# A change to a kernel

A Trainium2 kernel in raw Bass. Each change is traced through the code before it is run; then its result is given, and at the end why.

## The inputs

The reference program's inputs, by name, type and shape:

~~~text
x: float32 [4, 96, 56, 56]
L0_conv_w_qkv: float32 [144, 96]
L0_conv_w_proj: float32 [96, 48]
L0_conv_b_proj: float32 [96]
L1_conv_w_in: float32 [384, 96]
L1_conv_conv_w: float32 [192, 1, 3, 3]
L1_conv_conv_b: float32 [192]
L1_conv_x_proj_weight: float32 [8, 38, 192]
L1_conv_dt_projs_weight: float32 [8, 192, 6]
L1_conv_dt_projs_bias: float32 [8, 192]
L1_conv_A_logs: float32 [1536, 16]
L1_conv_Ds: float32 [1536]
L1_conv_ln_w: float32 [192]
L1_conv_ln_b: float32 [192]
L1_conv_w_out: float32 [96, 192]
L2_conv_w1: float32 [192, 96]
L2_conv_b1: float32 [192]
L2_conv_w2: float32 [96, 192]
L2_conv_b2: float32 [96]
L2_conv_ln_w: float32 [96]
L2_conv_ln_b: float32 [96]
L3_conv_in_proj_w: float32 [384, 96]
L3_conv_conv_w: float32 [192, 1, 3, 3]
L3_conv_conv_b: float32 [192]
L3_conv_x_proj_w: float32 [4, 38, 192]
L3_conv_dt_proj_w: float32 [4, 192, 6]
L3_conv_dt_proj_b: float32 [4, 192]
L3_conv_A_log: float32 [4, 192, 16]
L3_conv_Ds: float32 [4, 192]
L3_conv_ln_g: float32 [192]
L3_conv_ln_b: float32 [192]
L3_conv_c1_w: float32 [384, 192, 1, 1]
L3_conv_c1_b: float32 [384]
L3_conv_bn1_g: float32 [384]
L3_conv_bn1_b: float32 [384]
L3_conv_bn1_m: float32 [384]
L3_conv_bn1_v: float32 [384]
L3_conv_c2_w: float32 [384, 1, 3, 3]
L3_conv_c2_b: float32 [384]
L3_conv_bn2_g: float32 [384]
L3_conv_bn2_b: float32 [384]
L3_conv_bn2_m: float32 [384]
L3_conv_bn2_v: float32 [384]
L3_conv_c3_w: float32 [96, 384, 1, 1]
L3_conv_c3_b: float32 [96]
L3_conv_se1_w: float32 [48, 96]
L3_conv_se1_b: float32 [48]
L3_conv_se2_w: float32 [96, 48]
L3_conv_se2_b: float32 [96]
~~~

## The kernel

This version passes the check below. Parts that the changes do not touch are left out, as marked.

~~~python
from contextlib import ExitStack
import numpy as np
import concourse.bass as bass
from concourse import mybir
F32 = mybir.dt.float32
BF16 = mybir.dt.bfloat16
ALU = mybir.AluOpType
ACT = mybir.ActivationFunctionType
AX = mybir.AxisListType
H = W = 56
L = H * W
T = 448
NT = L // T
C = 96
NI = 4
class Chip:
    def __init__(self, nc, ctx, D):
        self.nc, self.D, self.names = nc, D, 0
        self.PS = ctx.enter_context(nc.psum_tensor("PS", [128, 8, 512], F32))
    def sb(self, ctx, name, shape, dt=F32):
        self.names += 1
        return ctx.enter_context(self.nc.sbuf_tensor(f"{name}_{self.names}", shape, dt))
    def sem(self, ctx, name):
        self.names += 1
        return ctx.enter_context(self.nc.semaphore(f"{name}_{self.names}"))
# ... lines 26 to 49 left out
def view(t, off, dims, parts=None):
    base = t[:] if not isinstance(t, bass.AP) else t
    p = list(base.ap[0])
    if parts is not None:
        p[1] = parts
    return bass.AP(base.tensor, base.offset + off, [p] + [list(d) for d in dims])
def rows8(ap):
    return ap.rearrange("p (a b) -> p a b", b=56)
class Norm:
    def __init__(self, chip, sems, K, small, bank):
        self.PS, self.K, self.small = chip.PS, K, small
# ... lines 61 to 73 left out
    def dve(self, e, k, x):
        if k:
            e.wait_ge(self.dv, 5 * k)
        e.reduce_sum(self.s, x, axis=AX.X).then_inc(self.dv, 1)
# ... lines 78 to 80 left out
        e.tensor_scalar(x, x, self.m, None, ALU.subtract).then_inc(self.dv, 1)
        e.wait_ge(self.ac, 2 * k + 2)
        e.reciprocal(self.s, self.r).then_inc(self.dv, 1)
        e.wait_ge(self.dv, 5 * k + 4)
        e.tensor_scalar(x, x, self.s, None, ALU.mult).then_inc(self.dv, 1)
def prologue(chip, ctx, D):
# ... lines 87 to 92 stand in the diff
    with ExitStack() as c2:
        sems = Sems(chip, c2)
        ld = sems("const_ld")
        wide = chip.sb(c2, "selw", [C, 16, 128])
        def sp(e):
            for name in ("ident", "gn", "blk", "mean96"):
# ... lines 99 to 101 left out
        def dve(e):
            e.memset(K["ones"][:], 1.0)
            e.memset(K["eps5"][:], 1e-5)
            e.memset(K["one"][:], 1.0)
            e.memset(K["mone"][:], -1.0)
# ... lines 107 to 112 stand in the diff
        chip.stage(none, none, dve, none, sp)
        sems.zero()
    return K
KT = [(t * 128, min(128, L - t * 128)) for t in range(25)]
NG, NS = 3 * NI, 13 * NT
NQ, NPR = 4, 5
PREP = 8 + 2 * NT + 25
def slot_tiles(pi):
    return range(2 * pi, min(2 * pi + 2, 25))
def max_units(at):
    return range(at * 175 // NS, (at + 1) * 175 // NS)
def prep_items(at):
    return [f for f in range(PREP) if 3 * f // 2 + 1 == at]
def finish_item(at):
    if 35 <= at < 35 + 2 * NT:
        return ("scale" if (at - 35) % 2 == 0 else "add"), (at - 35) // 2
    return {9: ("out", 0), 22: ("recip", 0)}.get(at, (None, 0))
def bank7_uses():
    n = {}
    def use(*key):
        n[key] = len(n)
    def prep(b, f):
        if f == 1 or f == 4:
            use("norm", b, f)
        elif f >= 8 and f < 8 + 2 * NT and f % 2 == 0:
            use("qk", b, (f - 8) // 2)
        elif f >= 8 + 2 * NT:
            use("v", b, f - 8 - 2 * NT)
    for f in range(PREP):
        prep(0, f)
    for i in range(7):
        use("rows", 0, i)
    last = None
    for g in range(NG):
        b, h = divmod(g, 3)
        for at in range(NS):
            if last is not None:
                use("comb", *last)
                last = None
            m = g * NS + at - 3
            if m >= 0 and m % 13 == 12:
                last = divmod(m // 13, NT)
            what, qc = finish_item(at)
            if g and what == "add":
                use("add", g - 1, qc)
# ... lines 158 to 160 left out
        if g + 1 < NG:
            for i in range(7):
                use("rows", g + 1, i)
    use("comb", NG - 1, NT - 1)
    for qc in range(NT):
        use("add", NG - 1, qc)
    return n
def attention(chip, K, D, src, dst, scr):
    PS = chip.PS
    scale = float(C) ** -0.5
    B7 = bank7_uses()
    with ExitStack() as ctx:
# ... lines 173 to 179 left out
        Q = [sb(f"Q{h}", [99, L], BF16) for h in range(NQ)]
        KK = [sb(f"K{h}", [99, L], BF16) for h in range(NQ)]
# ... lines 182 to 193 left out
        sems = Sems(chip, ctx)
# ... lines 195 to 200 left out
        stack_ld = [sems("stack_ld") for _ in range(NQ)]
# ... lines 202 to 208 left out
        def pe(e):
# ... lines 210 to 254 left out
            def pv(m):
                g, at = divmod(m, NS)
                qc, pi = divmod(at, 13)
                b, h = divmod(g, 3)
                if at == 0 and h == 0:
                    e.wait_ge(b7_free, B7["v", b, 24] + 1)
                e.wait_ge(s_exp, m + 1)
                if pi == 0 and m:
                    e.wait_ge(o_out, g * NT + qc)
                for i, t in enumerate(slot_tiles(pi)):
                    kn, j = KT[t][1], t % 4
                    a = e.matmul(PS[32 * j:32 * j + 32, 4, 0:T], V[0:kn, b % 2, t, h, :], Pr[0:kn, m % NPR, i, :],
                                 start=(t < 4), stop=(t > 20))
                a.then_inc(pv_done, 1)
# ... lines 269 to 272 left out
            def add(g, qc):
                e.wait_ge(scaled, g * NT + qc + 1)
                e.wait_ge(b7_free, B7["add", g, qc])
# ... lines 276 to 283 left out
            last = None
            for g in range(NG):
                b, h = divmod(g, 3)
                s = g % NQ
# ... lines 288 to 290 left out
                for at in range(NS):
                    qc, pi = divmod(at, 13)
# ... lines 293 to 296 left out
                    for i, t in enumerate(slot_tiles(pi)):
                        if i and units:
                            maximum(g + 1, units.pop(0))
                        k0, kn = KT[t]
                        a = e.matmul(PS[0:kn, 2 * (n % 2) + i, 0:T], KK[s][0:99, k0:k0 + kn],
                                     Q[s][0:99, qc * T:qc * T + T], start=True, stop=True)
                    a.then_inc(s_mm, 1)
                    if last is not None:
                        combine(*last)
                        last = None
                    if n >= 3:
                        pv(n - 3)
                        if (n - 3) % 13 == 12:
                            last = divmod((n - 3) // 13, NT)
                    what, fq = finish_item(at)
                    if g and what == "add":
                        add(g - 1, fq)
                    for u in units:
                        maximum(g + 1, u)
                    if h == 1 and b + 1 < NI:
                        for f in prep_items(at):
                            prep(b + 1, f)
# ... lines 319 to 321 left out
            for m in range(NG * NS - 3, NG * NS):
                pv(m)
            combine(NG - 1, NT - 1)
            for qc in range(NT):
                add(NG - 1, qc)
        def act(e):
            def prep(b, f):
                if f == 3:
                    e.wait_ge(gn_dve, 4 * b + 2)
                    if b:
                        for g in range(3 * b - 3, 3 * b):
                            e.wait_ge(stack_ld[g % NQ], stacked(g))
                    e.activation(parts[0][:], xg[:], ACT.Square, accum_out=v_).then_inc(gn_act, 1)
                elif f == 4:
                    e.wait_ge(b7_full, B7["norm", b, 4] + 1)
                    e.activation(r_, pm, ACT.Sqrt, bias=K["eps5"][0:C, :]).then_inc(b7_free, 1)
                elif 8 <= f < 8 + 2 * NT:
                    t = (f - 8) // 2
                    cols = slice(t * T, t * T + T)
                    if f % 2 == 0:
                        e.wait_ge(b7_full, B7["qk", b, t] + 1)
                        e.activation(parts[0][:, cols], PS[0:C, 7, 0:T], ACT.Copy).then_inc(qk_hi, 1)
                    else:
                        e.wait_ge(b7_free, B7["qk", b, t] + 1)
                        e.activation(parts[1][:, cols], rem[:, t % 2, :], ACT.Copy).then_inc(qk_mid, 1)
                elif f >= 8 + 2 * NT:
# ... lines 348 to 354 left out
                    e.activation(V[0:kn, b % 2, t, :, 0:16], PS[0:kn, 7, 0:48].rearrange("p (h d) -> p h d", h=3),
                                 ACT.Copy).then_inc(b7_free, 1)
            def rows(g, i):
# ... lines 358 to 360 left out
                e.activation(Q[g % NQ][96:99, q0:q0 + n], PS[0:3, 7, 0:n], ACT.Copy).then_inc(b7_free, 1)
            def out(m):
                g, qc = divmod(m // 13, NT)
                e.wait_ge(pv_done, m + 1)
                if g or qc >= 2:
                    back = divmod(g * NT + qc - 2, NT)
                    e.wait_ge(b7_full, B7["comb", back[0], back[1]] + 1)
                e.activation(ev[:, qc % 2, :], PS[:, 4, 0:T], ACT.Copy).then_inc(o_out, 1)
            def combine(g, qc):
# ... lines 370 to 372 left out
                e.activation(ost[:, g % 2, qc * T:qc * T + T], PS[0:32, 7, 0:T], ACT.Copy).then_inc(b7_free, 1)
# ... lines 374 to 377 left out
            last = None
            for g in range(NG):
                b, h = divmod(g, 3)
                for at in range(NS):
# ... lines 382 to 385 left out
                    if n >= NPR:
                        e.wait_ge(pv_done, n - NPR + 1)
                    e.activation(Pr[0:kn, n % NPR, 0:nt, :], PS[0:kn, 2 * (n % 2):2 * (n % 2) + nt, 0:T], ACT.Exp,
                                 scale=scale).then_inc(s_exp, 1)
                    if last is not None:
                        combine(*last)
                        last = None
                    if n >= 3 and (n - 3) % 13 == 12:
                        out(n - 3)
                        last = divmod((n - 3) // 13, NT)
# ... lines 396 to 403 left out
        def dve(e):
            def prep(b, f):
                x = xg[:]
                if f == 0:
                    e.wait_ge(xg_ld, 16 * (b + 1))
                    e.reduce_sum(s_, x, axis=AX.X).then_inc(gn_dve, 1)
# ... lines 410 to 412 left out
                elif f == 2:
                    e.wait_ge(b7_free, B7["norm", b, 1] + 1)
                    e.tensor_scalar(x, x, m_, None, ALU.subtract).then_inc(gn_dve, 1)
# ... lines 416 to 418 left out
                elif f == 6:
                    e.wait_ge(gn_dve, 4 * b + 3)
                    e.tensor_scalar(x, x, s_, None, ALU.mult).then_inc(gn_dve, 1)
                elif 8 <= f < 8 + 2 * NT:
                    t = (f - 8) // 2
                    cols = slice(t * T, t * T + T)
                    if f % 2 == 0:
                        e.wait_ge(qk_hi, NT * b + t + 1)
                        e.tensor_tensor(rem[:, t % 2, :], PS[0:C, 7, 0:T], parts[0][:, cols],
                                        ALU.subtract).then_inc(b7_free, 1)
                    else:
                        e.wait_ge(qk_mid, NT * b + t + 1)
                        e.tensor_tensor(parts[2][:, cols], rem[:, t % 2, :], parts[1][:, cols],
                                        ALU.subtract).then_inc(qk_low, 1)
            def maximum(g, u):
# ... lines 434 to 436 left out
                e.tensor_reduce(mx[0:qn, t, i:i + 1], PS[0:qn, 5 + n % 2, 0:T], AX.X, ALU.max).then_inc(mx_red, 1)
            def negative(g):
                steps = 5 * g
                e.wait_ge(mx_red, 175 * (g + 1))
                e.tensor_reduce(mr[:], mx[:], AX.X, ALU.max).then_inc(summed, 1)
                e.wait_ge(summed, steps + 1)
                e.tensor_scalar(mr[:], mr[:], -1.0, None, ALU.mult).then_inc(summed, 1)
# ... lines 444 to 448 left out
                e.tensor_tensor(mr2[:], mr[:], nm[:, :, 0], ALU.subtract).then_inc(summed, 1)
# ... lines 450 to 452 left out
                e.tensor_tensor(nm[:, :, 2], mr2[:], nm[:, :, 1], ALU.subtract).then_inc(neg, 1)
            def finish(g, what, qc):
# ... lines 455 to 459 left out
                elif what == "scale":
                    e.wait_ge(recip_in, 16 * (g + 1))
                    if g or qc >= 2:
                        back = divmod(g * NT + qc - 2, NT)
                        e.wait_ge(b7_full, B7["add", back[0], back[1]] + 1)
                    e.tensor_tensor(oh[:, qc % 2, :], ost[0:16, g % 2, cols], rb[:, cols], ALU.mult).then_inc(scaled, 1)
                elif what == "add":
                    x = xres[:, b % 2, cols]
                    e.wait_ge(b7_full, B7["add", g, qc] + 1)
                    if h == 0:
                        e.wait_ge(x_ld[b % 2], 16 * (b // 2 + 1))
                        e.scalar_tensor_tensor(out=x, in0=PS[0:C, 7, 0:T], scalar=bp[:], in1=x, op0=ALU.add,
                                               op1=ALU.add).then_inc(b7_free, 1)
                    else:
                        e.wait_ge(b7_free, B7["add", g - 1, qc] + 1)
                        e.tensor_tensor(x, PS[0:C, 7, 0:T], x, ALU.add).then_inc(b7_free, 1)
# ... lines 476 to 508 left out
        def sp(e):
# ... lines 510 to 517 left out
            def stack(g):
# ... lines 519 to 522 left out
                if g >= NQ:
                    e.wait_ge(s_mm, NS * (g - NQ + 1))
# ... lines 525 to 528 left out
            def finish(g, what, qc):
# ... lines 530 to 538 left out
                elif what == "recip":
# ... lines 540 to 545 left out
                elif what == "add" and h == 2:
                    cols = slice(qc * T, qc * T + T)
                    e.wait_ge(b7_free, B7["add", g, qc] + 1)
# ... lines 549 to 555 left out
            for g in range(NG):
                b, h = divmod(g, 3)
# ... lines 558 to 572 left out
            for qc in range(NT):
                finish(NG - 1, "add", qc)
# ... lines 575 to 579 left out
def pieces(order, j, w):
    j8 = 8 * j
    if order == 0:
        return [(j8 * w, [[w, 8], [1, 56]], 0, [[56, 8], [1, 56]])]
    if order == 1:
        return [(j8, [[1, 8], [w, 56]], 0, [[56, 8], [1, 56]])]
    step, n1 = (w + 1, 56 - j8) if order == 2 else (w - 1, j8 + 1)
    wrap = -56 if order == 2 else 56
    out = [(j8, [[1, 8], [step, n1]], 0, [[56, 8], [1, n1]])]
    if n1 < 56:
        out.append((j8 + wrap + n1 * step, [[1, 8], [step, 56 - n1]], n1, [[56, 8], [1, 56 - n1]]))
# ... lines 591 to 596 stand in the diff
L1 = Layer("l1", False, [(0, False), (1, False), (0, True), (1, True), (2, False), (3, False), (2, True), (3, True)], 64, 8)
L3 = Layer("l3", True, [(0, False), (0, True), (1, False), (1, True)], 56, 0)
VT = [(0, 1, 2, 3, 5), (0, 1, 2, 3, 5), (0, 1, 3, 5)]
def edges(e, pad, done):
    e.memset(view(pad, 0, [[58 * 58, 3], [57 * 58, 2], [1, 58]]), 0.0)
    e.memset(view(pad, 58, [[58 * 58, 3], [58, 56], [57, 2]]), 0.0).then_inc(done, 1)
def diagonals(e, K, diag, cw, done):
    for c in range(3):
        for k in range(9):
            a = e.tensor_scalar(diag[:, c, k, :], K["ident"][:], cw[:, c, k:k + 1], None, ALU.mult)
    a.then_inc(done, 1)
def taps(e, acc, pad, cw, c, t, done, group):
    o = rows8(acc)
    for k in range(9):
        dy, dx = k // 3, k % 3
        x = pad[:, c, 8 * t + dy:8 * t + dy + 8, dx:dx + 56]
        if k == 0:
            e.tensor_scalar(o, x, cw[:, c, 0:1], None, ALU.mult).then_inc(done, 1)
        else:
            e.wait_ge(done, 9 * group + k)
            e.scalar_tensor_tensor(out=o, in0=x, scalar=cw[:, c, k:k + 1], in1=o, op0=ALU.mult,
                                   op1=ALU.add).then_inc(done, 1)
def front(chip, K, D, lay, pair, src, xc, zd):
    PS, pre, w = chip.PS, lay.pre, lay.width
    tiles = [(t, c) for c0 in (0, 3) for t in range(NT) for c in range(c0, c0 + 3)]
    order = [(c, t) for c in range(3) for t in (0, 2, 1, 4, 3, 6, 5)]
    with ExitStack() as ctx:
# ... lines 624 to 633 left out
        sems = Sems(chip, ctx)
# ... lines 635 to 641 left out
        def image(c, t):
            return view(xc, c * H * w + 8 * t * w, [[w, 8], [1, 56]])
# ... lines 644 to 668 left out
        def act(e):
# ... lines 670 to 673 left out
            for t, c in tiles:
                e.wait_ge(full, n + 1)
                if c < 3:
                    e.activation(pad[:, c, 1 + 8 * t:9 + 8 * t, 1:57], rows8(PS[:, n % 4, 0:T]),
                                 ACT.Copy).then_inc(drained, 1)
                else:
                    if t:
                        e.wait_ge(z_out[c - 3], 16 * t)
                    e.activation(zst[:, c - 3, :], PS[:, n % 4, 0:T],
                                 ACT.Copy if lay.ratio else ACT.Silu).then_inc(drained, 1)
# ... lines 684 to 720 left out
        def sp(e):
# ... lines 722 to 725 left out
            for n, (t, c) in enumerate(tiles):
# ... lines 727 to 733 left out
NHC, NTR, NH = 3, 3, 3
def scans(chip, K, D, lay, pair, xc, yacc, bcd):
    PS, pre, w = chip.PS, lay.pre, lay.width
    NK, ratio = len(lay.scans), lay.ratio
    ON_DVE = 1 if ratio else 2
    NBS = 5 if ratio else 6
    HB, YB, XB = (3, 4, 7) if ratio else (2, 4, 7)
    NA, NW = (4, 3) if ratio else (2, 0)
    NQS = NK * NT
    NG = 16 * NQS
    NU = 3 * NG
    n = H * w
    X = PS[:, XB, 0:T]
    def use(q, what, c=0):
        return 7 * q + {"proj": 0, "delta": 1, "total": 4}[what] + c
    def tile(q):
        k, j = divmod(q, NT)
        order, rev = lay.scans[k]
        return k, j, order, rev, (NT - 1 - j if rev else j)
    with ExitStack() as ctx:
# ... lines 754 to 758 left out
        ds = sb("ds", [128, 3, NK])
        dsum = sb("dsum", [128, 3])
        xs, dl, du = sb("xs", [128, 3, T]), sb("dl", [128, 2, 3, T]), sb("du", [128, 2, 3, T])
        w1 = sb("w1", [128, 3, T])
        if ratio:
# ... lines 764 to 773 left out
        Hc = sb("Hc", [128, NHC, 3, T])
        st = sb("st", [128, 16, 3])
        sems = Sems(chip, ctx)
        c_ld, set_up, a_exp, y_init = sems("c_ld"), sems("set_up"), sems("a_exp"), sems("y_init")
        xp_ld = [sems("xp_ld") for _ in range(2)]
        x_full, x_free, xs_ready = sems("x_full"), sems("x_free"), sems("xs_ready")
        rows_out = sems("rows_out")
        bc_ld = [sems("bc_ld") for _ in range(NBS)]
        expd, onep, minus, logd = (sems(s) for s in ("expd", "onep", "minus", "logd"))
        du_ready, cs_ready = sems("du_ready"), sems("cs_ready")
        total_read = cs_ready if ratio else du_ready
        t_done, a_done, s_done, h_done, hp_done, y_done = (sems(s + "_done") for s in ("t", "a", "s", "h", "hp", "y"))
        w_done, t2_done = sems("w_done"), sems("t2_done")
        st_done, y_free = sems("st_done"), sems("y_free")
        def decay_at(u):
            return Ar[:, u % NA, :] if ratio else PS[:, u % NA, 0:T]
        def state_at(g, c):
            return PS[:, HB + c, 0:T] if c < ON_DVE else Hr[:, g % NH, c - ON_DVE, :]
        def logs(q):
            return cs[:, q % 2] if ratio else lg
        def pe(e):
            def proj(q):
# ... lines 796 to 798 left out
                if q:
                    e.wait_ge(x_free, use(q, "proj"))
                    e.wait_ge(total_read, 3 * q)
                for c in range(3):
                    a = e.matmul(PS[0:76, XB, 0:T], xp[:, k % 2, c, :], xs[:, c, :], start=(c == 0), stop=(c == 2))
                a.then_inc(x_full, 1)
            def pre_delta(q, c):
                e.wait_ge(x_free, use(q, "delta", c))
                e.matmul(X, dw[:, q // NT % 2, c, :], dts[:], start=True, stop=True).then_inc(x_full, 1)
# ... lines 808 to 818 stand in the diff
            def prepare(q, r):
                if r == 1:
                    proj(q)
                elif 2 <= r < 5:
                    pre_delta(q, r - 2)
                elif 8 <= r < 11:
                    total(q, r - 8)
# ... lines 826 to 847 stand in the diff
                k, j, order, rev, jj = tile(q)
                if q:
                    e.wait_ge(x_full, use(q - 1, "proj") + 1)
                    e.wait_ge(du_ready, 3 * q)
                for off, dims, ro, rd in pieces(order, jj, w):
                    ro, rd = run_dims(ro, rd, rev)
                    a = e.activation(view(xs, c * T + ro, rd), view(xc, c * n + off, dims), ACT.Copy)
                a.then_inc(xs_ready, 1)
            def keep_rows(q):
                if q:
                    e.wait_ge(rows_out, 32 * q)
                e.wait_ge(x_full, use(q, "proj") + 1)
                e.activation(rows[:], PS[0:64, XB, 0:T], ACT.Copy)
            def keep_dts(q):
                if q:
                    e.wait_ge(x_full, use(q - 1, "delta", 2) + 1)
                e.activation(dts[:], PS[64:76, XB, 0:T], ACT.Copy).then_inc(x_free, 1)
            def absolute(q, c):
# ... lines 866 to 868 left out
                e.wait_ge(x_full, use(q, "delta", c) + 1)
                e.activation(du[:, s, c, :], X, ACT.Abs, bias=db[:, k, c:c + 1])
            def positive(q, c):
                s, k = q % 2, q // NT
                e.activation(dl[:, s, c, :], X, ACT.Relu, bias=db[:, k, c:c + 1]).then_inc(x_free, 1)
            def expo(q, c):
                d = du[:, q % 2, c, :]
                e.wait_ge(x_free, use(q, "delta", c) + 1)
                e.activation(d, d, ACT.Exp, scale=-1.0).then_inc(expd, 1)
            def one_plus(q, c):
                e.wait_ge(expd, 3 * q + c + 1)
                if q:
                    e.wait_ge(x_full, use(q - 1, "total", c) + 1)
                e.activation(w1[:, c, :], du[:, q % 2, c, :], ACT.Identity, bias=K["one"][:]).then_inc(onep, 1)
            def minus_w(q, c):
                e.wait_ge(onep, 3 * q + c + 1)
                e.activation(w1[:, c, :], w1[:, c, :], ACT.Identity, scale=-1.0, bias=K["one"][:]).then_inc(minus, 1)
            def loga(q, c):
                if ratio and q:
                    e.wait_ge(cs_ready, 3 * q)
                e.activation(logs(q)[:, c, :], du[:, q % 2, c, :], ACT.Ln, bias=K["one"][:]).then_inc(logd, 1)
            def delta(q, c):
                e.wait_ge(x_full, use(q, "total", c) + 1)
                e.activation(dl[:, q % 2, c, :], X, ACT.Copy).then_inc(x_free, 1)
            def prepare(q, s):
                if s < 3:
                    gather(q, s)
                elif s == 6:
                    keep_rows(q)
                elif s == 7:
                    keep_dts(q)
                elif s in (9, 12, 15):
                    absolute(q, s // 3 - 3)
                elif s in (10, 13, 16):
# ... lines 903 to 919 stand in the diff
                e.wait_ge(x_free, use(q, "total", 2) + 1)
                if u >= NA:
                    e.wait_ge(s_done, u - NA + 1)
                e.activation(decay_at(u), dl[:, q % 2, c, :], ACT.Exp, scale=A[:, q // NT, c, nn:nn + 1]).then_inc(a_done, 1)
            def weight(u):
                g, c = divmod(u, 3)
                q, nn = divmod(g, 16)
                e.wait_ge(cs_ready, 3 * (q + 1))
                if u >= NW:
                    e.wait_ge(s_done, u - NW + 1)
                e.activation(PS[:, u % NW, 0:T], cs[:, q % 2, c, :], ACT.Tanh, scale=A2[:, q // NT, c, nn:nn + 1],
                             bias=K["lneps"][:]).then_inc(w_done, 1)
            def keep_psum(g):
                nn = g % 16
                e.wait_ge(h_done, ON_DVE * (g + 1))
                e.activation(st[:, nn, 0:ON_DVE], PS[:, HB:HB + ON_DVE, T - 1], ACT.Copy).then_inc(st_done, 1)
            def keep_sbuf(g):
                nn = g % 16
                e.wait_ge(s_done, 3 * g + 3)
                e.activation(st[:, nn, ON_DVE:3], Hr[:, g % NH, :, T - 1], ACT.Copy).then_inc(st_done, 1)
            e.wait_ge(c_ld, 48)
            if not ratio:
                e.activation(A[:], A[:], ACT.Exp).then_inc(a_exp, 1)
# ... lines 943 to 971 stand in the diff
                if q:
                    e.wait_ge(cs_ready, 3 * q)
                if q >= 2:
                    e.wait_ge(w_done, 48 * (q - 1))
# ... lines 976 to 981 stand in the diff
                g, c = divmod(u, 3)
                e.wait_ge(w_done, u + 1)
                e.wait_ge(t_done, g + 1)
                p = PS[:, u % NW, 0:T]
                e.scalar_tensor_tensor(out=p, in0=p, scalar=1.0, in1=Tr[:, g % NTR, c, :], op0=ALU.add,
                                       op1=ALU.mult).then_inc(t2_done, 1)
            def scan(g, c):
                u = 3 * g + c
                q, nn = divmod(g, 16)
                e.wait_ge(a_done, u + 1)
                if ratio:
# ... lines 993 to 995 left out
                if c < ON_DVE and g:
                    e.wait_ge(h_done, ON_DVE * (g - 1) + c + 1)
                    e.wait_ge(st_done, 2 * g - 1)
                elif c >= ON_DVE and g >= NH:
                    e.wait_ge(hp_done, g - NH + 1)
                    e.wait_ge(st_done, 2 * (g - NH + 1))
                e.tensor_tensor_scan(state_at(g, c), decay_at(u), PS[:, u % NW, 0:T] if ratio else Tr[:, g % NTR, c, :],
                                     0.0 if q % NT == 0 else st[:, nn, c:c + 1], ALU.mult, ALU.add).then_inc(s_done, 1)
            def project(g, c):
                e.wait_ge(s_done, 3 * g + c + 1)
# ... lines 1006 to 1023 stand in the diff
                e.wait_ge(set_up, 1)
                e.tensor_scalar(A[:], A[:], -1.0, None, ALU.mult).then_inc(set_up, 1)
                e.wait_ge(set_up, 2)
                e.tensor_scalar(A2[:], A2[:], -1.0, None, ALU.mult).then_inc(set_up, 1)
            else:
                e.wait_ge(a_exp, 1)
                e.tensor_scalar(A[:], A[:], -1.0, None, ALU.mult).then_inc(set_up, 1)
            e.reduce_sum(dsum[:], ds[:], axis=AX.X).then_inc(set_up, 1)
            e.wait_ge(set_up, 4 if ratio else 2)
            for c in range(3):
                y = yacc[:, c * n:(c + 1) * n]
                if ratio:
                    e.memset(y, 0.0).then_inc(set_up, 1)
                    e.wait_ge(set_up, 5 + c)
                    a = e.tensor_scalar(y, y, dsum[:, c:c + 1], None, ALU.add)
                else:
                    a = e.tensor_scalar(y, xc[:, c * n:(c + 1) * n], dsum[:, c:c + 1], None, ALU.mult)
            if lay.dup:
                a.then_inc(set_up, 1)
                e.wait_ge(set_up, 3)
                a = e.memset(view(yacc, 56, [[w, 3 * H], [1, w - 56]]), 0.0)
            a.then_inc(y_init, 1)
            for r in range(16):
                prepare(0, r)
            if ratio:
# ... lines 1049 to 1065 stand in the diff
                    prepare(q + 1, r)
# ... lines 1067 to 1076 stand in the diff
                e.tensor_tensor(left, left, view(yacc, 56, [[w, 3 * H], [1, 8]]), ALU.add)
        def pool(e):
            def inputs(q, c):
                s = q % 2
                e.wait_ge(x_free, use(q, "total", c) + 1)
                e.tensor_tensor(du[:, s, c, :], dl[:, s, c, :], xs[:, c, :], ALU.mult).then_inc(du_ready, 1)
            def prepare(q, r):
                if ratio and 10 <= r < 13:
                    inputs(q, r - 10)
            def input1(g):
# ... lines 1087 to 1089 left out
                if g >= NTR and ratio:
                    e.wait_ge(t2_done, 3 * (g - NTR + 1))
                elif g >= NTR:
                    e.wait_ge(s_done, 3 * (g - NTR + 1))
                b = BC[:, g % NBS, 0:1, :].broadcast_to([128, 3, T])
                e.tensor_tensor(Tr[:, g % NTR], du[:, q % 2], b, ALU.mult).then_inc(t_done, 1)
            def project(g):
                e.wait_ge(s_done, 3 * g + 3)
                if g >= NHC:
                    e.wait_ge(y_done, 3 * (g - NHC) + 3)
                m = 3 - ON_DVE
                c_ = BC[:, g % NBS, 1:2, :].broadcast_to([128, m, T])
                e.tensor_tensor(Hc[:, g % NHC, ON_DVE:3], Hr[:, g % NH], c_, ALU.mult).then_inc(hp_done, 1)
            for r in range(16):
                prepare(0, r)
            input1(0)
            input1(1)
            for g in range(NG):
                q, r = divmod(g, 16)
                if g:
                    project(g - 1)
                if g + 2 < NG:
                    input1(g + 2)
                if q + 1 < NQS:
                    prepare(q + 1, r)
            project(NG - 1)
        def sp(e):
            def load(k):
                s = k % 2
                if k >= 2:
                    e.wait_ge(x_full, use((k - 1) * NT - 1, "delta", 2) + 1)
                e.dma_start(xp[:, s], D[pre + "xp"][k]).then_inc(xp_ld[s], 16)
                e.dma_start(dw[:, s], D[pre + "dw"][k]).then_inc(xp_ld[s], 16)
            def put_rows(q):
                if q >= 2:
                    e.wait_ge(t_done, 16 * (q - 1))
                e.wait_ge(x_free, use(q, "proj") + 1)
                for i in range(2):
                    e.dma_start(bcd[q % 2, :, i, :], rows[32 * i:32 * i + 32, :]).then_inc(rows_out, 16)
            def spread(g):
                q, nn = divmod(g, 16)
                if nn == 0:
# ... lines 1132 to 1136 left out
                for m in range(2):
                    e.dma_start(BC[64 * m:64 * m + 64, g % NBS],
                                bcd[q % 2, 16 * m + nn:16 * m + nn + 1].broadcast_to([64, 2, T])).then_inc(bc_ld[g % NBS], 16)
            for t, k in ((A, "A"), (db, "db"), (ds, "ds")):
# ... lines 1141 to 1145 left out
            for g in range(NG):
                q, r = divmod(g, 16)
                if q % NT == 0 and r == 0 and q // NT + 1 < NK:
                    load(q // NT + 1)
                if q + 1 < NQS and r == 3:
# ... lines 1151 to 1155 left out
class TailNorm:
    def __init__(self, chip, sb, sems, K, yacc, w):
        self.PS, self.K, self.yacc, self.w = chip.PS, K, yacc, w
# ... lines 1159 to 1163 left out
    def y(self, c, t):
        return view(self.yacc, c * H * self.w + 8 * t * self.w, [[self.w, 8], [1, 56]])
# ... lines 1166 to 1209 left out
class Gate:
# ... lines 1211 to 1215 left out
    def dve(self, e):
        e.wait_ge(self.norm.inverse, NT)
        for t in range(NT):
            s = t % 2
            r = rows8(self.norm.rstd[:, t * T:t * T + T])
            for c in range(3):
                y = self.norm.y(c, t)
                e.scalar_tensor_tensor(out=y, in0=y, scalar=self.lg[:, c:c + 1], in1=r, op0=ALU.mult,
                                       op1=ALU.mult).then_inc(self.scaled, 1)
# ... lines 1225 to 1236 left out
def tail1(chip, K, D, pair, src, dst, yacc, zd):
    PS, w = chip.PS, L1.width
    with ExitStack() as ctx:
# ... lines 1240 to 1242 left out
        sems = Sems(chip, ctx)
        wo_zero, w_ld, l_ld = sems("wo_zero"), sems("w_ld"), sems("l_ld")
        norm = TailNorm(chip, sb, sems, K, yacc, w)
# ... lines 1246 to 1261 left out
        def dve(e):
# ... lines 1263 to 1266 left out
            for u in range(2 * NT):
# ... lines 1268 to 1272 left out
                e.tensor_tensor(yo[:, s, :], PS[0:C, 4 + u % 2, 0:T], xr[:, s, :], ALU.add).then_inc(added, 1)
# ... lines 1274 to 1299 left out
class Fold:
    def __init__(self, sb, sems, name, K, bias):
        self.K, self.bias = K, bias
# ... lines 1303 to 1306 left out
    def dve(self, e):
# ... lines 1308 to 1311 left out
        e.tensor_tensor(o[:, 0], o[:, 1], t[:, 0], ALU.mult).then_inc(self.step, 1)
        e.wait_ge(self.step, 2)
        e.tensor_tensor(o[:, 1], self.bias, t[:, 2], ALU.subtract).then_inc(self.step, 1)
        e.wait_ge(self.step, 3)
        e.tensor_tensor(o[:, 1], o[:, 1], o[:, 0], ALU.mult).then_inc(self.step, 1)
        e.wait_ge(self.step, 4)
        e.tensor_tensor(o[:, 1], o[:, 1], t[:, 1], ALU.add).then_inc(self.step, 1)
# ... lines 1319 to 1323 left out
def tail3_norm(chip, outer, K, D, pair, yacc, zd, b1, b2):
    keep = lambda n, s, d=F32: chip.sb(outer, n, s, d)
    with ExitStack() as ctx:
        sems = Sems(chip, ctx)
        folds = [Fold(keep, sems, f"bn{i + 1}", K, b[:]) for i, b in enumerate((b1, b2))]
# ... lines 1329 to 1331 left out
        norm = TailNorm(chip, sb, sems, K, yacc, L3.width)
# ... lines 1333 to 1356 left out
def tail3_block(chip, K, D, pair, src, dst, yacc, folds):
    PS, w = chip.PS, L3.width
    bn1, bn2 = folds
    n = H * w
    with ExitStack() as ctx:
        sb = lambda n, s, d=F32: chip.sb(ctx, n, s, d)
        w1, cw, w3 = sb("w1", [128, 2, 3, 384]), sb("cw", [128, 3, 9]), sb("w3", [128, 3, C])
# ... lines 1364 to 1371 left out
        sems = Sems(chip, ctx)
# ... lines 1373 to 1457 left out
        def dve(e):
            e.memset(w1[:], 0.0).then_inc(w1_zero, 1)
            e.wait_ge(w_ld, 112)
            for i in range(2):
# ... lines 1462 to 1469 left out
                e.reduce_sum(sm[:], sums[:], axis=AX.X).then_inc(pooled, 1)
                e.wait_ge(se_act, 2 * i + 2)
                e.tensor_scalar(s2[:], s2[:], 1.0, None, ALU.add).then_inc(se_dve, 1)
                e.wait_ge(se_dve, i + 1)
                e.wait_ge(x_ld, 16 * (i + 1))
                e.scalar_tensor_tensor(out=xr[:], in0=t3[:], scalar=s2[:], in1=xr[:], op0=ALU.mult,
                                       op1=ALU.add).then_inc(y_ready, 1)
# ... lines 1477 to 1494 left out
def ssm(chip, K, D, lay, src, dst, zd, bcd):
    w = lay.width
    for pair in range(2):
        with ExitStack() as ctx:
            yacc = chip.sb(ctx, "yacc", [128, 3 * H * w])
            with ExitStack() as c2:
                xc = chip.sb(c2, "xc", [128, 3 * H * w])
# ... lines 1502 to 1504 left out
def local(chip, K, D, src, dst):
    with ExitStack() as ctx:
        sb = lambda n, s, d=F32: chip.sb(ctx, n, s, d)
        W = dict(w1=sb("w1", [C, 192]), b1=sb("b1", [C, 2]), w2=sb("w2", [C, 2, C]), b2=sb("b2", [C, 1]),
# ... lines 1509 to 1511 left out
def local_image(chip, K, D, W, src, dst, first):
    PS = chip.PS
    NQ = 28
    w1, b1, w2, b2, lg, lb, mask = (W[k] for k in ("w1", "b1", "w2", "b2", "l2lg", "l2lb", "mask"))
# ... lines 1516 to 1519 left out
    with ExitStack() as ctx:
# ... lines 1521 to 1524 left out
        S, R, E = sb("S", [112, 2, 2, T]), sb("R", [112, 2, 2, T]), sb("E", [112, 2, 2, T])
# ... lines 1526 to 1530 left out
        sems = Sems(chip, ctx)
# ... lines 1532 to 1538 left out
        sim, masked, topped, negated, replaced, expd = (sems(s) for s in ("sim", "masked", "topped", "negated",
# ... lines 1540 to 1545 left out
        def pe(e):
# ... lines 1547 to 1566 left out
            for i in range(55):
# ... lines 1568 to 1570 left out
                e.transpose(PS[0:112, 6 + i % 2, 0:C], xg[:, 56 * r0:56 * r0 + 112],
                            K["ident"][0:C, 0:C]).then_inc(turned, 1)
# ... lines 1573 to 1608 left out
            e.wait_ge(added, NQ)
# ... lines 1610 to 1620 left out
        def act(e):
# ... lines 1622 to 1647 left out
            for i in range(55):
                e.wait_ge(turned, i + 1)
                e.activation(FE[:, i, :], PS[0:112, 6 + i % 2, 0:C], ACT.Copy).then_inc(kept, 1)
            def exponent(t):
# ... lines 1652 to 1655 left out
                e.activation(flat(E, s), flat(S, s), ACT.Exp, bias=nb[:, s:s + 1]).then_inc(expd, 1)
            def keep(t):
# ... lines 1658 to 1660 left out
                for h in range(2):
                    e.wait_ge(w_turned, 2 * t + h + 1)
                    e.activation(WT[:, s, 4 * h:4 * h + 4].rearrange("p b c -> p (b c)"), PS[0:112, 4 + h, 0:T],
                                 ACT.Copy).then_inc(w_kept, 1)
# ... lines 1665 to 1677 left out
        def dve(e):
# ... lines 1679 to 1683 left out
            for t in range(NT + 2):
                if 0 <= t - 1 < NT:
# ... lines 1686 to 1688 left out
                    e.tensor_tensor(xl[:, cols], xg[:, cols], PS[0:C, 2 + u % 2, 0:T], ALU.subtract).then_inc(centred, 1)
                if t >= 2:
# ... lines 1691 to 1699 left out
                    e.tensor_tensor(xl[:, cols], xl[:, cols], dev[:, s, :], ALU.mult).then_inc(xl_scaled, 1)
                    e.wait_ge(len_inv, u + 1)
                    e.tensor_tensor(xn[:, cols], xg[:, cols], len_[:, s, :], ALU.mult).then_inc(xn_ready, 1)
                    e.wait_ge(xl_scaled, u + 1)
                    e.tensor_scalar(xl[:, cols], xl[:, cols], lg[:], lb[:], ALU.mult, ALU.add).then_inc(xl_ready, 1)
            def choose(t):
                s = t % 2
                e.wait_ge(expd, t + 1)
                e.wait_ge(replaced, t + 1)
                e.scalar_tensor_tensor(out=flat(E, s), in0=flat(R, s), scalar=-2e9, in1=flat(E, s), op0=ALU.is_le,
                                       op1=ALU.mult, accum_out=den[:, s, 0:1]).then_inc(chosen, 1)
            def mask_(t):
# ... lines 1712 to 1714 left out
                if t >= 2:
                    e.wait_ge(expd, t - 1)
                e.tensor_tensor(S[:, s], PS[0:112, 2 * s:2 * s + 2, 0:T],
                                mask[:, mo:mo + 2 * T].rearrange("p (a b) -> p a b", b=T), ALU.add).then_inc(masked, 1)
# ... lines 1719 to 1726 left out
            def scale(t):
                s = t % 2
                e.wait_ge(divided, t + 1)
                e.tensor_scalar(flat(E, s), flat(E, s), den[:, s, 1:2], None, ALU.mult).then_inc(scaled, 1)
            def negate(t):
                s = t % 2
                e.wait_ge(topped, t + 1)
                e.tensor_scalar(nb[:, s:s + 1], m8[:, s, 0:1], -1.0, None, ALU.mult).then_inc(negated, 1)
                e.match_replace(flat(R, s), m8[:, s, :], flat(S, s), -3e9).then_inc(replaced, 1)
            def add(t):
# ... lines 1737 to 1783 left out
        K = prologue(chip, ctx, D)
# ... lines 1785 to 1891 left out
~~~

## The check

Each version is built for the chip and then run in the instruction-level simulator with its race detector on. The run must end, and the outputs must be finite and agree with the reference within bounds. A version can fail by a data race, a semaphore race, a deadlock, NaN or inf, wrong values, a read of memory that it has not written, or a refusal by the build. The simulator fills memory that was never written with NaN and refuses most reads of bytes that still belong to an earlier tile.

## Change 1, to the kernel above

~~~diff
--- before.py
+++ after.py
@@ -87,6 +87,7 @@
     K = {}
     for name, shape, dt in (("ident", [128, 128], F32), ("gn", [C, C], F32), ("blk", [128, 128], F32),
                             ("mean96", [C, C], F32), ("sel", [C, 16, 128], BF16), ("identb", [128, 128], BF16),
+                            ("nident", [128, 128], F32),
                             ("ones", [128, 128], F32), ("eps5", [128, 1], F32), ("one", [128, 1], F32),
                             ("mone", [128, 1], F32), ("lneps", [128, 1], F32)):
         K[name] = chip.sb(ctx, name, shape, dt)
@@ -107,6 +108,7 @@
             e.memset(K["lneps"][:], 13.815510557964274)
             e.wait_ge(ld, 80)
             e.tensor_copy(K["identb"][:], K["ident"][:])
+            e.tensor_scalar(K["nident"][:], K["ident"][:], -1.0, None, ALU.mult)
             e.tensor_copy(K["sel"][:], wide[:])
         def none(e):
             pass
@@ -591,6 +593,9 @@
     return out
 def run_dims(off, dims, rev):
     return (T - 1 - off, [[-s, n] for s, n in dims]) if rev else (off, dims)
+def mirrored(off, dims, ro, rd):
+    back = lambda o, ds: o + sum((k - 1) * s for s, k in ds)
+    return back(off, dims), [[-s, k] for s, k in dims], T - 1 - back(ro, rd), rd
 class Layer:
     def __init__(self, pre, ratio, scans, width, dup):
         self.pre, self.ratio, self.scans, self.width, self.dup = pre, ratio, scans, width, dup
@@ -808,11 +813,11 @@
             def total(q, c):
                 s = q % 2
                 e.wait_ge(x_free, use(q, "total", c))
-                e.wait_ge(minus, 3 * q + c + 1)
+                e.wait_ge(minus, q + 1 if ratio else 3 * q + c + 1)
                 if c:
                     e.wait_ge(total_read, 3 * q + c)
                 e.matmul(X, K["ident"][:], du[:, s, c, :], start=True, stop=False)
-                e.matmul(X, K["ident"][:], w1[:, c, :], start=False, stop=False)
+                e.matmul(X, K["nident" if ratio else "ident"][:], w1[:, c, :], start=False, stop=False)
                 e.wait_ge(logd, 3 * q + c + 1)
                 e.matmul(X, K["ident"][:], logs(q)[:, c, :], start=False, stop=False)
                 e.matmul(X, K["ident"][:], dl[:, s, c, :], start=False, stop=True).then_inc(x_full, 1)
@@ -826,22 +831,32 @@
             def gather_n(g):
                 q, nn = divmod(g, 16)
                 for c in range(3):
+                    if nn == 0:
+                        seed(q, c)
                     if c < ON_DVE:
                         e.wait_ge(h_done, ON_DVE * g + c + 1)
                     elif c == ON_DVE:
                         e.wait_ge(hp_done, g + 1)
-                    if nn == 0 and q:
-                        e.wait_ge(y_free, 3 * (q - 1) + c + 1)
-                    e.matmul(PS[:, YB + c, 0:T], K["ident"][:], Hc[:, g % NHC, c, :], start=(nn == 0),
+                    e.matmul(PS[:, YB + c, 0:T], K["ident"][:], Hc[:, g % NHC, c, :], start=False,
                              stop=(nn == 15)).then_inc(y_done, 1)
+            def seed(q, c):
+                k, j, order, rev, jj = tile(q)
+                if q:
+                    e.wait_ge(y_free, 3 * (q - 1) + c + 1)
+                else:
+                    e.wait_ge(y_init, 1)
+                for i, p in enumerate(pieces(order, jj, w)):
+                    off, dims, ro, rd = mirrored(*p) if rev else p
+                    e.matmul(view(PS[:, YB + c, :], ro, rd), K["ident"][:], view(yacc, c * n + off, dims),
+                             start=(i == 0), stop=False)
             for r in range(16):
                 prepare(0, r)
             for g in range(NG):
                 q, r = divmod(g, 16)
+                if q + 1 < NQS:
+                    prepare(q + 1, r)
                 if g:
                     gather_n(g - 1)
-                if q + 1 < NQS:
-                    prepare(q + 1, r)
             gather_n(NG - 1)
         def act(e):
             def gather(q, c):
@@ -903,17 +918,21 @@
                     positive(q, s // 3 - 3)
                 elif s in (11, 14, 17):
                     expo(q, s // 3 - 3)
-                elif 18 <= s < 21:
+                elif not ratio and 18 <= s < 21:
                     one_plus(q, s - 18)
-                elif 21 <= s < 24:
+                elif not ratio and 21 <= s < 24:
                     minus_w(q, s - 21)
-                elif ratio and s == 24:
-                    for c in range(3):
-                        loga(q, c)
                 elif not ratio and 24 <= s < 27:
                     loga(q, s - 24)
                 elif s in (28, 31, 34):
                     delta(q, s // 3 - 9)
+            def merge(q, c):
+                k, j, order, rev, jj = tile(q)
+                e.wait_ge(y_done, 48 * q + 45 + c + 1)
+                for off, dims, ro, rd in pieces(order, jj, w):
+                    ro, rd = run_dims(ro, rd, rev)
+                    a = e.activation(view(yacc, c * n + off, dims), view(PS[:, YB + c, :], ro, rd), ACT.Copy)
+                a.then_inc(y_free, 1)
             def decay(u):
                 g, c = divmod(u, 3)
                 q, nn = divmod(g, 16)
@@ -943,29 +962,52 @@
                 e.preload_act_table_set("natural_log_exp_and_others")
             for s in range(48):
                 prepare(0, s)
+                if ratio and s == 24:
+                    e.preload_act_table_set("natural_log_exp_and_others")
+                    for c in range(3):
+                        loga(0, c)
+                    e.preload_act_table_set("exp_and_others")
             e.wait_ge(set_up, 3 if ratio else 1)
-            for u in range(2):
-                decay(u)
-                if ratio:
-                    weight(u)
-            for u in range(NU):
+            made = 0
+            for u in range(-2, NU):
                 g, c = divmod(u, 3)
                 q, r = divmod(g, 16)
-                if u + 2 < NU:
-                    decay(u + 2)
-                    if ratio:
-                        weight(u + 2)
+                s = 3 * r + c
+                if ratio and u + 2 < NU:
+                    weight(u + 2)
+                while made < min(u + 3, NU):
+                    decay(made)
+                    made += 1
+                if u < 0:
+                    continue
                 if c == 2:
                     keep_sbuf(g)
+                if q and 3 <= s < 6:
+                    merge(q - 1, s - 3)
                 if q + 1 < NQS:
-                    prepare(q + 1, 3 * r + c)
+                    prepare(q + 1, s)
+                    if ratio and s == 24:
+                        e.preload_act_table_set("natural_log_exp_and_others")
+                        for i in range(3):
+                            loga(q + 1, i)
+                            if i < 2:
+                                decay(made)
+                                made += 1
+                        e.preload_act_table_set("exp_and_others")
                 if c == 1:
                     keep_psum(g)
+            for c in range(3):
+                merge(NQS - 1, c)
         def dve(e):
             def inputs(q, c):
                 s = q % 2
                 e.wait_ge(x_free, use(q, "total", c) + 1)
                 e.tensor_tensor(du[:, s, c, :], X, xs[:, c, :], ALU.mult).then_inc(du_ready, 1)
+            def one_less(q):
+                e.wait_ge(expd, 3 * (q + 1))
+                if q:
+                    e.wait_ge(x_full, use(q - 1, "total", 2) + 1)
+                e.tensor_scalar(w1[:], du[:, q % 2], 1.0, 1.0, ALU.add, ALU.subtract).then_inc(minus, 1)
             def cumsum(q, c):
                 s = q % 2
                 e.wait_ge(x_free, use(q, "total", c) + 1)
@@ -976,6 +1018,8 @@
                 e.tensor_tensor_scan(cs[:, s, c, :], one, X, 0.0 if q % NT == 0 else cs[:, 1 - s, c, T - 1:T],
                                      ALU.mult, ALU.add).then_inc(cs_ready, 1)
             def prepare(q, r):
+                if ratio and r == 7:
+                    one_less(q)
                 if 9 <= r < 12:
                     (cumsum if ratio else inputs)(q, r - 9)
             def input2(u):
@@ -1006,18 +1050,6 @@
                 if g >= NHC:
                     e.wait_ge(y_done, 3 * (g - NHC) + c + 1)
                 e.tensor_tensor(Hc[:, g % NHC, c, :], state_at(g, c), BC[:, g % NBS, 1, :], ALU.mult).then_inc(h_done, 1)
-            def merge(q, c):
-                k, j, order, rev, jj = tile(q)
-                e.wait_ge(y_done, 48 * q + 45 + c + 1)
-                if q or c:
-                    e.wait_ge(y_free, 3 * q + c)
-                else:
-                    e.wait_ge(y_init, 1)
-                for off, dims, ro, rd in pieces(order, jj, w):
-                    ro, rd = run_dims(ro, rd, rev)
-                    o = view(yacc, c * n + off, dims)
-                    a = e.tensor_tensor(o, view(PS[:, YB + c, :], ro, rd), o, ALU.add)
-                a.then_inc(y_free, 1)
             e.wait_ge(c_ld, 48)
             if ratio:
                 e.tensor_scalar(A2[:], A[:], 0.5, None, ALU.mult).then_inc(set_up, 1)
@@ -1049,17 +1081,12 @@
                 input2(0)
             for g in range(NG):
                 q, r = divmod(g, 16)
-                last = q - 1 if q and r == 1 else None
                 if ratio:
                     input2(3 * g + 1)
                 scan(g, 0)
-                if last is not None:
-                    merge(last, 0)
                 if ratio:
                     input2(3 * g + 2)
                 scan(g, 1)
-                if last is not None:
-                    merge(last, 1)
                 for c in range(ON_DVE):
                     project(g, c)
                 if q + 1 < NQS:
@@ -1067,10 +1094,6 @@
                 if ratio and g + 1 < NG:
                     input2(3 * g + 3)
                 scan(g, 2)
-                if last is not None:
-                    merge(last, 2)
-            for c in range(3):
-                merge(NQS - 1, c)
             if lay.dup:
                 e.wait_ge(y_free, 3 * NQS)
                 left = view(yacc, 0, [[w, 3 * H], [1, 8]])
~~~

### Trace

1. The hunks in order:
- Prologue: a new `K["nident"]` [128,128] F32, written on DVE from `K["ident"]`.
- `mirrored`: start offsets and steps for reversed scans.
- PE `total`: new `minus` threshold, and `nident` against `w1` when `ratio`; bank 7.
- PE `gather_n` and `seed`: `yacc` goes into banks 4..6 by matmul, `Hc` follows with `start=False`; `prepare` moves before `gather_n`.
- ACT `prepare`: in ratio, `one_plus`, `minus_w` and the old `loga` slot go; `merge` arrives as a Copy.
- ACT loop: weight before decay, a `made` counter, `loga` between two table loads at s=24.
- DVE: `one_less` at r=7; `merge` and its waits go.

2. `nident`: DVE runs `tensor_scalar(nident, ident, -1.0)` after `wait_ge(ld, 80)`, the wait that already covers `tensor_copy(identb, ident)`. No other new read precedes that write. It adds 512 bytes per partition. The total cannot be formed from the printed allocations.

3. `mirrored`: the old reverse map sends source `off+i*s` to `T-1-ro-i*rs`. The new one starts at the last source element, with destination `T-1-ro-sum((k-1)rs)` and positive steps. Order 0, j=0: ro=0, dims [[56,8],[1,56]], back=392+55=447, destination start 0. The source starts at `off+7w+55` and steps by -w, -1. Order 3, j=0: n1=1 gives 8 columns at ro=0, rows 0,56,...,392, so the destination starts at 447-392=55. The second piece has 8x55 columns, ro=1, back=1+392+54=447, destination 0. Together 8+440=448 columns, disjoint. The map is right.

4. Does a two-piece seed keep its first piece? `start=(i == 0)` clears the bank's bits and writes piece 0. Piece 1 finds clear bits and overwrites, as the Trainium skill's PSUM page describes. All 448 columns then have the bit set, so 16 `Hc` matmuls with `start=False` add. The operands are fp32 SBUF to fp32 PSUM, at most 448 columns in one bank. This closes.

5. Who orders `yacc`? Seed(0,c) waits `y_init` 1, raised by DVE's last initialising write. Seed(q,c) waits `y_free >= 3(q-1)+c+1`, raised by merge(q-1,c). Merge(q,c) waits `y_done >= 48q+45+c+1`, which follows the seed on PE. For q=1, c=0: seed waits 1; merge(1,0) waits 94 = 48+45+1. Because seed waited for the previous merge, the removed `y_free`/`y_init` waits are carried through `y_done`. Nothing else writes the region between seed and merge, so Copy equals the old add. The final DVE `left` waits `y_free >= 3*NQS`.

6. Can the merge and seed deadlock? Merge(q-1,0) sits at ACT u=48q+3 and needs gather_n(16q-1), issued by PE at iteration 16q. PE meets seed(q,0) at 16q+1, after `proj(q+1)`; that needs ACT gathers at u=48q..48q+2, before the merges. DVE first needs gather_n(16q) in project(16q+3). With NA=2, ACT at u=48q+5 issues decay(48q+7), which waits `s_done` 48q+6, in group 16q+1. No cycle.

7. PE `prepare` before `gather_n`: total(q+1,0) at iteration 16q+8 blocks gather_n(16q+7), with 16q+6 done. It needs `logd`, from ACT u=48q+24. DVE there needs only gather_n(16q+4) for project(16q+7). In ratio, total(1) at 16q+9 needs cumsum(0), which DVE meets after project(16q+9), needing gather_n(16q+6). Total(2) needs cumsum(1), after project(16q+10), needing gather_n(16q+7), done at 16q+8. No cycle.

8. `one_less(q)` waits `expd` 3(q+1) and, for old readers of `w1`, `x_full` use(q-1,"total",2)+1. It raises `minus` once per q, matching `q + 1 if ratio`. It gives fl(1+e)-1, and `nident` makes it negative, as `minus_w` did. Values agree.

9. The extra decays: at u=48q+24, `made` is 48q+27. Decay(48q+27) waits `s_done` 48q+24, decay(48q+28) waits 48q+25, i.e. scan u=48q+24, whose weight and decay are already issued. Exp is in the ln-and-exp set, and the Tanh weights run after `exp_and_others` is back. At u=-2 and -1, weight(0), decay(0), weight(1), decay(1) go out. This closes.

10. Which waits left with `one_plus` in ratio? `loga(q, c)` reads `du[:, q % 2, c, :]`, written on ACT by `expo`, `then_inc(expd, 1)`. Its only wait is `if ratio and q: e.wait_ge(cs_ready, 3 * q)`. The ordering before came from `one_plus`: `e.wait_ge(expd, 3 * q + c + 1)`, earlier on the same queue. That is gone from ACT in ratio. Does another wait replace it?

11. Steady state: at u=48q+24, weight(48q+26) waits `s_done >= 48q+24`. That is scan 48q+23, issued by DVE after `one_less(q+1)`, which waited `expd >= 3(q+2)`. Covered for all three chunks.

12. Start, q=0: ACT runs `prepare(0,s)` with no decays or scans between. s=11 expo(0,0); s=13 positive(0,1); s=14 expo(0,1), waiting `x_free` from positive(0,1), behind expo(0,0) on the in-order queue. s=16 positive(0,2); s=17 expo(0,2), waiting positive(0,2)'s increment, which lies behind expo(0,1). So chunks 0 and 1 are covered. s=18..23 issue nothing in ratio. At s=24: table load, loga(0,0), loga(0,1), loga(0,2), with no wait because q=0. No wait after expo(0,2) covers its completion before loga(0,2) reads `du[:, 0, 2, :]`.

13. Do the instructions between save it? The Trainium skill's Vector page, "The DRAIN you can't avoid", says a same-engine read after write needs a semaphore, and reports a ScalarE case read stale. It also measured that one intervening DVE op removes the staleness, and the table load carries a drain by the ScalarE page. Neither is a semaphore edge. This kernel waits even across intervening ops: absolute, positive, then expo waits on positive's `x_free`; `minus_w` waits `onep` across two others. Whether the detector counts the table load as an ordering point is not shown.

14. Weighing: the maps, seed bits, banks, thresholds and queues close. The open place is expo(0,2) to loga(0,2) in L3's start, a same-engine read after write on `du` that no wait orders. It recurs on every run of the L3 scan. The forecast is a reported data race; the residual chance of passing is the table load being treated as a drain.

Verdict before the run: it fails with a data race (chance of passing: 40 in 100).

### Result

The version failed with a data race.

~~~text
RaceCondition: Single-core race (core 0)
READ(du_586) without proper synchronization with prior op WRITE(du_586) which is Activation instruction #15033, but this READ is only synchronized with Activation instructions through #15032.
Prior Instruction I-143081 : ACT Activation wait:S[x_free_605]>=4 out=[dt.float32@du_586_set+896:[[2688, 128], [1, 448]]] in=[dt.float32@du_586_set+896:[[2688, 128], [1, 448]], 0, -1, 0] func=ActivationFunctionType.Exp  update:S[expd_613]++1
Current Instruction I-143085 : ACT Activation out=[dt.float32@cs_588_set+896:[[2688, 128], [1, 448]]] in=[dt.float32@du_586_set+896:[[2688, 128], [1, 448]], dt.float32@one_10_set:[[1, 128], [1, 1]], 1, 0] func=ActivationFunctionType.Ln  update:S[logd_616]++1
~~~

## Trying a fix

Step 12 found it: the WRITE is `expo(0, 2)`, I-143081, ACT #15033, and the READ is `loga(0, 2)`, I-143085, on `du_586` at +896 = 2*448, synchronized only through #15032. `loga` itself must supply the `expd` wait that left with `one_plus`.

~~~diff
--- before.py
+++ after.py
@@ -900,4 +900,6 @@
                 e.activation(w1[:, c, :], w1[:, c, :], ACT.Identity, scale=-1.0, bias=K["one"][:]).then_inc(minus, 1)
             def loga(q, c):
+                if ratio:
+                    e.wait_ge(expd, 3 * q + c + 1)
                 if ratio and q:
                     e.wait_ge(cs_ready, 3 * q)
~~~

For `loga(0, 2)` the wait is `expd >= 3`, met only when `expo(0, 2)` completes, so the read is ordered. All three `expo` calls precede the `loga` calls on ACT, so no deadlock arises, and the removed `one_plus` used the same threshold. No memory is added and the ratio table loads stay. The remaining risk is a second fault in the later L3 steps, such as the early decays or the merges, which this stop may have hidden. Chance of passing: 83 in 100.

The patched version passed the check.

The run confirms that a wait on `expd` inside `loga` orders the read at q=0; it shows no second fault behind this one, and the patched version was not run on a chip. The patch cures the fault. By step 11, the same wait asks for nothing new from q=1 on. It gives up no part of the change: the moved `one_less`, the merges and the seeds stay, and layers without `ratio` are untouched.

## Why change 1 failed

The rule comes from the message: a same-engine read needs a wait or an explicit drain covering the earlier write's completion. Before the change, `one_plus` waited on `expd` on the ACT queue before any `loga`; `elif not ratio and 18 <= s < 21:` took that away for ratio.

Chip harm is unclear (not run). The Trainium skill's Vector page says a same-engine read-after-write is unsafe without a semaphore, but measured that one intervening DVE op removed the staleness. Here a table load and two Ln ops intervene, and the ScalarE page gives a set switch a DRAIN. Harm is therefore unlikely but not excluded.

The trace in hindsight. Step 12 decided it, after step 10 asked which wait had left with `one_plus`. The result settles step 13's open doubt: the detector does not count the table load, or the two Ln ops after it, as ordering the write before the read. Step 11's reading that the steady state is covered is consistent with the printed waits, but no run tested it alone, since the patched version also waits there. Step 2 left the space total open; the patched version, with `nident` in it, passed. That pass also agrees with steps 3 to 9, which found the maps, seeds and queues sound.

To carry over. When an op is moved off an engine, list the waits it carried for later ops on that queue, and test the first pass (q=0), where the `if q` waits are absent and no steady-state wait stands in.
